# A change to a kernel

A Trainium2 kernel in Tile. Each change is traced through the code before it is run; then its result is given, and at the end why.

## The inputs

The reference program's inputs, by name, type and shape:

~~~text
L0_attn_a_hidden_states: float32 [2, 512, 512]
L0_attn_a_q_codes: int32 [512, 4096]
L0_attn_a_q_scales: float32 [4, 4096]
L0_attn_a_k_codes: int32 [512, 1024]
L0_attn_a_k_scales: float32 [4, 1024]
L0_attn_a_v_codes: int32 [512, 1024]
L0_attn_a_v_scales: float32 [4, 1024]
L0_attn_a_o_codes: int32 [4096, 512]
L0_attn_a_o_scales: float32 [32, 512]
L0_attn_b_Wq: float32 [512, 512]
L0_attn_b_Wk: float32 [512, 128]
L0_attn_b_Wv: float32 [512, 128]
L0_attn_b_Wo: float32 [512, 512]
L0_ffn_gate_w: float32 [8, 512]
L0_ffn_lora_A: float32 [8, 64, 512]
L0_ffn_lora_B: float32 [8, 512, 64]
~~~

## The kernel

This version passes the check below.

~~~python
from contextlib import ExitStack
import numpy as np
import concourse.bass as bass
import concourse.tile as tile
from concourse import mybir
from concourse.bass import ts
from concourse.masks import make_causal_mask, make_identity
from concourse._compat import with_exitstack
F32 = mybir.dt.float32
I32 = mybir.dt.int32
F32R = mybir.dt.float32r
AF = mybir.ActivationFunctionType
ALU = mybir.AluOpType
AX = mybir.AxisListType
PSUM = bass.MemoryType.PSUM
P = 128
B, S, DM = 2, 512, 512
NT = S // P
NC = DM // P
A_NH, A_NKV, A_HD = 32, 8, 128
A_G = A_NH // A_NKV
U = 512
B_NH, B_NKV, B_HD = 32, 8, 16
B_G = B_NH // B_NKV
STRIP = 32
NCH = B_NH // 4
NE, RANK = 8, 64
EPS = 1e-5
MASK = -1e30
@with_exitstack
def kernel_body(
    ctx: ExitStack,
    tc: tile.TileContext,
    x_in: bass.AP,
    q_codes: bass.AP,
    q_scales: bass.AP,
    k_codes: bass.AP,
    k_scales: bass.AP,
    v_codes: bass.AP,
    v_scales: bass.AP,
    o_codes: bass.AP,
    o_scales: bass.AP,
    wq_b: bass.AP,
    wkv_b: bass.AP,
    wo_b: bass.AP,
    gate_w: bass.AP,
    lora_a: bass.AP,
    lora_b: bass.AP,
    rope_a: bass.AP,
    rope_b: bass.AP,
    out: bass.AP,
):
    nc = tc.nc
    const = ctx.enter_context(tc.tile_pool(name="const", bufs=1))
    big = ctx.enter_context(tc.tile_pool(name="big", bufs=2))
    small = ctx.enter_context(tc.tile_pool(name="small", bufs=4))
    x = {}
    def load_x(which):
        for b in range(B):
            xb = big.tile([P, NT, DM], F32, tag="big", name=f"x_{which}_{b}")
            for t in range(NT):
                nc.sync.dma_start(xb[:, t, :], x_in[b, ts(t, P), :])
                x[b, t] = xb[:, t, :]
    load_x("a")
    ident = const.tile([P, P], F32, tag="ident", name="ident")
    make_identity(nc, ident)
    mask = const.tile([P, P], F32, tag="mask", name="mask")
    make_causal_mask(nc, mask, MASK)
    eps = const.tile([P, 1], F32, tag="eps", name="eps")
    nc.gpsimd.memset(eps, EPS)
    order = const.tile([P, NE], F32, tag="order", name="order")
    for e in range(NE):
        nc.gpsimd.memset(order[:, e : e + 1], float(NE - e))
    def norm_transposed(b, which, pool, tag, take=None):
        var = small.tile([P, NT, 2], F32, tag="mv", name=f"mv_{which}_{b}")
        for t in range(NT):
            st = small.tile([P, 6], F32, tag="st", name=f"st_{which}_{b}_{t}")
            nc.vector.bn_stats(st, x[b, t])
            nc.vector.bn_aggr(var[:, t, :], st)
        std = small.tile([P, NT], F32, tag="std", name=f"std_{which}_{b}")
        nc.scalar.activation(std, var[:, :, 1], AF.Sqrt, bias=eps)
        rstd = small.tile([P, NT], F32, tag="rstd", name=f"rstd_{which}_{b}")
        nc.vector.reciprocal(rstd, std)
        xT = None if take else xtp.tile([P, NC, S], F32, tag="xnT", name=f"xnT_{which}_{b}")
        for t in range(NT):
            xn = x[b, t] if take else lnp.tile([P, DM], F32, tag="xn", name=f"xn_{which}_{b}_{t}")
            nc.vector.tensor_scalar(
                xn, x[b, t], var[:, t, 0:1], rstd[:, t : t + 1], ALU.subtract, ALU.mult
            )
            pt = pool.tile([P, NC, P], F32, tag=tag, name=f"pxT_{which}_{b}_{t}")
            for c in range(NC):
                nc.tensor.transpose(pt[:, c, :], xn[:, ts(c, P)], ident)
            if take:
                take(t, pt)
            else:
                nc.scalar.copy(xT[:, :, ts(t, P)], pt)
        return xT
    with ExitStack() as actx:
        wpool = actx.enter_context(tc.tile_pool(name="w", bufs=4))
        wkvp = actx.enter_context(tc.tile_pool(name="wkv", bufs=2))
        xp = actx.enter_context(tc.tile_pool(name="xa", bufs=1))
        kvp = actx.enter_context(tc.tile_pool(name="kv", bufs=4))
        tabs = actx.enter_context(tc.tile_pool(name="tabs", bufs=1))
        rp = actx.enter_context(tc.tile_pool(name="rope", bufs=2))
        qtp = actx.enter_context(tc.tile_pool(name="qT", bufs=4))
        pp = actx.enter_context(tc.tile_pool(name="p", bufs=2))
        ptp = actx.enter_context(tc.tile_pool(name="pT", bufs=2))
        atp = actx.enter_context(tc.tile_pool(name="attnT", bufs=2))
        ps_mm = actx.enter_context(tc.tile_pool(name="ps_mm", bufs=2, space=PSUM))
        ps_sc = actx.enter_context(tc.tile_pool(name="ps_sc", bufs=2, space=PSUM))
        ps_tp = actx.enter_context(tc.tile_pool(name="ps_tp", bufs=2, space=PSUM))
        ps_o = actx.enter_context(tc.tile_pool(name="ps_o", bufs=2, space=PSUM))
        def own_scales(scales, rows, what):
            sc = rp.tile([P, P], F32, tag="own", name=f"rows_{what}")
            nc.sync.dma_start(sc[:rows], scales.rearrange("u (r d) -> (u r) d", d=P))
            tp = ps_tp.tile([P, P], F32, tag="tp", name=f"ps_s_{what}")
            nc.tensor.transpose(tp[:, :rows], sc[:rows], ident[:rows, :rows])
            own = tabs.tile([P, P], F32, tag=f"s{what}", name=f"s_{what}")
            nc.vector.tensor_copy(own[:, :rows], tp[:, :rows])
            return own
        def whole(codes, u, what, pool=wpool):
            cd = big.tile([P, NC * U], I32, tag="big", name=f"codes_{what}_{u}")
            nc.sync.dma_start(cd, codes[u])
            w = pool.tile([P, NC, U], F32R, tag="w", name=f"w_{what}_{u}")
            nc.scalar.activation(w.rearrange("p c n -> p (c n)"), cd, AF.Copy, bias=-8.0)
            return w
        def halves(src, hi, lo):
            nc.scalar.copy(hi, src)
            nc.vector.tensor_tensor(lo, src, hi.bitcast(F32), ALU.subtract)
        own = {
            "k": own_scales(k_scales, 2 * 4 * NC, "k"),
            "v": own_scales(v_scales, 2 * 4 * NC, "v"),
            "q": own_scales(q_scales, 8 * 4 * NC, "q"),
        }
        so = own_scales(o_scales, A_NH * NC, "o")
        tab = tabs.tile([P, 2, S], F32, tag="tab", name="tab")
        nc.sync.dma_start(tab, rope_a)
        tri = tabs.tile([P, S], F32, tag="tri", name="tri")
        nc.gpsimd.memset(tri[:, : S - P], 0.0)
        nc.gpsimd.tensor_copy(tri[:, S - P :], mask)
        xh, xl = {}, {}
        for b in range(B):
            xh[b] = xp.tile([P, NC, S], F32R, tag=f"xh{b}", name=f"xh_{b}")
            xl[b] = xp.tile([P, NC, S], F32R, tag=f"xl{b}", name=f"xl_{b}")
            norm_transposed(
                b, "a", ps_tp, "tp",
                lambda t, pt, b=b: halves(pt, xh[b][:, :, ts(t, P)], xl[b][:, :, ts(t, P)]),
            )
        acc = {b: xp.tile([P, NC, S], F32, tag=f"acc{b}", name=f"acc_{b}") for b in range(B)}
        def projected(kind, w, u, h, b, nm):
            r = rp.tile([P, S], F32, tag=f"r{kind}", name=f"r_{nm}")
            for c in range(NC):
                ps = ps_mm.tile([P, S], F32, tag="mm", name=f"ps_{nm}_{c}")
                nc.tensor.matmul(ps, w[:, c, ts(h, A_HD)], xh[b][:, c, :], start=True, stop=False)
                nc.tensor.matmul(ps, w[:, c, ts(h, A_HD)], xl[b][:, c, :], start=False, stop=True)
                n = (u * NC + c) * 4 + h
                s = own[kind][:, n : n + 1]
                if c == 0:
                    nc.scalar.activation(r, ps, AF.Copy, scale=s)
                else:
                    nc.vector.scalar_tensor_tensor(r, ps, s, r, ALU.mult, ALU.add)
                yield
            return r
        def rotated(dst, kind, w, u, h, b, nm):
            r = yield from projected(kind, w, u, h, b, nm)
            rs = rp.tile([P, S], F32, tag=f"rs{kind}", name=f"rs_{nm}")
            nc.vector.tensor_tensor(rs[0:64], r[64:128], tab[64:128, 1, :], ALU.mult)
            nc.vector.tensor_tensor(rs[64:128], r[0:64], tab[0:64, 1, :], ALU.mult)
            nc.gpsimd.tensor_tensor(r, r, tab[:, 0, :], ALU.mult)
            nc.gpsimd.tensor_tensor(dst, r, rs, ALU.add)
            yield
        def values_of(dst, w, u, h, b, nm):
            r = yield from projected("v", w, u, h, b, nm)
            tp = ps_tp.tile([P, NT, P], F32, tag="tp", name=f"tp_{nm}")
            for t in range(NT):
                nc.tensor.transpose(tp[:, t, :], r[:, ts(t, P)], ident)
            nc.scalar.copy(dst, tp)
            yield
        def softmaxed(prs, qT, kT, nm):
            for i in range(NT):
                n = (i + 1) * P
                if i % 2 == 0:
                    den = small.tile([P, 2], F32, tag="den", name=f"den_{nm}_{i}")
                sc = ps_sc.tile([P, S], F32, tag="sc", name=f"sc_{nm}_{i}")
                nc.tensor.matmul(sc[:, :n], qT[:, ts(i, P)], kT[:, :n], start=True, stop=True)
                nmx = small.tile([P, 1], F32, tag="nmx", name=f"nmx_{nm}_{i}")
                nc.vector.tensor_tensor_reduce(
                    sc[:, :n], sc[:, :n], tri[:, S - n :], -(A_HD**-0.5), 3e38,
                    ALU.add, ALU.min, nmx,
                )
                pr = pp.tile([P, n], F32, tag=f"p{i}", name=f"p_{nm}_{i}")
                nc.scalar.activation(
                    pr, sc[:, :n], AF.Exp, bias=nmx, scale=-1.0,
                    accum_out=den[:, i % 2 : i % 2 + 1],
                )
                prs.append(pr)
                if i % 2:
                    rden = small.tile([P, 2], F32, tag="rden", name=f"rden_{nm}_{i}")
                    nc.vector.reciprocal(rden, den)
                    for j in (i - 1, i):
                        nc.gpsimd.tensor_scalar(
                            prs[j], prs[j], rden[:, j % 2 : j % 2 + 1], 1.0, ALU.mult, ALU.mult
                        )
                yield
        def weighted(ah, al, prs, v, nm):
            pT = ptp.tile([P, NT, S], F32, tag="pT", name=f"pT_{nm}")
            for i in range(NT):
                tp = ps_tp.tile([P, NT, P], F32, tag="tp", name=f"tp_{nm}_{i}")
                for j in range(i + 1):
                    nc.tensor.transpose(tp[:, j, :], prs[i][:, ts(j, P)], ident)
                nc.scalar.copy(pT[:, 0 : i + 1, ts(i, P)], tp[:, 0 : i + 1, :])
                yield
            av = ps_tp.tile([P, S], F32, tag="tp", name=f"av_{nm}")
            for j in range(NT):
                nc.tensor.matmul(
                    av[:, j * P :], v[:, j, :], pT[:, j, j * P :], start=(j == 0), stop=(j == NT - 1)
                )
            halves(av, ah, al)
            yield
        def output(w, h, head, b, ah, al, nm):
            for n in range(NC):
                ps = ps_o.tile([P, S], F32, tag="o", name=f"ps_o_{nm}_{n}")
                nc.tensor.matmul(ps, w[:, h, ts(n, P)], ah, start=True, stop=False)
                nc.tensor.matmul(ps, w[:, h, ts(n, P)], al, start=False, stop=True)
                s, to = so[:, head * NC + n : head * NC + n + 1], acc[b][:, n, :]
                if head == 0:
                    nc.scalar.activation(to, ps, AF.Copy, scale=s)
                elif n == 0:
                    part = rp.tile([P, S], F32, tag="part", name=f"part_{nm}")
                    nc.scalar.activation(part, ps, AF.Copy, scale=s)
                    nc.gpsimd.tensor_tensor(to, to, part, ALU.add)
                else:
                    nc.vector.scalar_tensor_tensor(to, ps, s, to, ALU.mult, ALU.add)
                yield
        def in_turn(*stages):
            stages = list(stages)
            while stages:
                stages = [st for st in stages if next(st, stages) is not stages]
        kTs, vs, wkv = {}, {}, {}
        def keys_values(g):
            u, h = divmod(g, 4)
            if h == 0:
                wkv["k"] = whole(k_codes, u, "k", wkvp)
                wkv["v"] = whole(v_codes, u, "v", wkvp)
            for b in range(B):
                kTs[g, b] = kvp.tile([P, S], F32, tag="kT", name=f"kT_{g}_{b}")
                vs[g, b] = kvp.tile([P, NT, P], F32, tag="v", name=f"v_{g}_{b}")
                yield from rotated(kTs[g, b], "k", wkv["k"], u, h, b, f"k_{g}_{b}")
                yield from values_of(vs[g, b], wkv["v"], u, h, b, f"v_{g}_{b}")
        def some(stage, n):
            for _ in range(n):
                next(stage, None)
                yield
        in_turn(keys_values(0))
        units = [(g, b, h) for g in range(A_NKV) for b in range(B) for h in range(A_G)]
        wq, wo, qTs, prs, ats = {}, {}, {}, {}, {}
        for n in range(len(units) + 4):
            turn = []
            def at(lag):
                if 0 <= n - lag < len(units):
                    g, b, h = units[n - lag]
                    return (g, b, h, f"{g}_{b}_{h}")
            if at(3):
                g, b, h, nm = at(3)
                ats[g, b, h] = [
                    atp.tile([P, S], F32R, tag=f"a{k}", name=f"a{k}_{nm}") for k in "hl"
                ]
                turn.append(weighted(*ats[g, b, h], prs.pop((g, b, h)), vs[g, b], nm))
            if at(0):
                g, b, h, nm = at(0)
                if (b, h) == (0, 0):
                    wq[g] = whole(q_codes, g, "q")
                    wo[g] = whole(o_codes, g, "o")
                    more = keys_values(g + 1) if g + 1 < A_NKV else iter(())
                qTs[g, b, h] = qtp.tile([P, S], F32, tag="qT", name=f"qT_{nm}")
                turn.append(rotated(qTs[g, b, h], "q", wq[g], g, h, b, f"q_{nm}"))
            if at(4):
                g, b, h, nm = at(4)
                turn.append(output(wo[g], h, g * A_G + h, b, *ats.pop((g, b, h)), nm))
            if at(2):
                g, b, h, nm = at(2)
                prs[g, b, h] = []
                turn.append(softmaxed(prs[g, b, h], qTs.pop((g, b, h)), kTs[g, b], nm))
            turn.append(some(more, 3))
            in_turn(*turn)
        load_x("r")
        for b in range(B):
            for t in range(NT):
                tp = ps_tp.tile([P, NC, P], F32, tag="tp", name=f"px_{b}_{t}")
                for n in range(NC):
                    nc.tensor.transpose(tp[:, n, :], acc[b][:, n, ts(t, P)], ident)
                nc.vector.tensor_tensor(
                    x[b, t], x[b, t], tp.rearrange("p n f -> p (n f)"), ALU.add
                )
    xtp = ctx.enter_context(tc.tile_pool(name="xnT", bufs=2))
    lnp = ctx.enter_context(tc.tile_pool(name="ln", bufs=2))
    w2 = ctx.enter_context(tc.tile_pool(name="w2", bufs=1))
    gw = w2.tile([P, NC, NE], F32, tag="gw", name="gw")
    nc.sync.dma_start(gw, gate_w)
    la = w2.tile([P, NC, NE * RANK], F32, tag="la", name="la")
    nc.sync.dma_start(la, lora_a.rearrange("(c p) n -> p c n", p=P))
    lb = w2.tile([P, NC, DM], F32, tag="lb", name="lb")
    nc.sync.dma_start(lb, lora_b.rearrange("(c p) n -> p c n", p=P))
    wq2 = w2.tile([P, NC, DM], F32, tag="wq2", name="wq2")
    nc.sync.dma_start(wq2, wq_b.rearrange("(c p) n -> p c n", p=P))
    wkv2 = w2.tile([P, NC, 256], F32, tag="wkv2", name="wkv2")
    nc.sync.dma_start(wkv2, wkv_b.rearrange("(c p) n -> p c n", p=P))
    wo2 = w2.tile([P, B_G, DM], F32, tag="wo2", name="wo2")
    for kh in range(2):
        for s in range(4):
            nc.sync.dma_start(
                wo2[s * STRIP + kh * B_HD : s * STRIP + (kh + 1) * B_HD, :, :],
                wo_b[ts(kh * 4 + s, B_G * B_HD), :].rearrange("(g d) n -> d g n", d=B_HD),
            )
    tabb = w2.tile([P, NT, 4, B_HD], F32, tag="tabb", name="tabb")
    nc.sync.dma_start(tabb, rope_b)
    tri = w2.tile([P, S], F32, tag="tri", name="tri")
    nc.gpsimd.memset(tri[:, : S - P], 0.0)
    nc.gpsimd.tensor_copy(tri[:, S - P :], mask)
    qpads = [w2.tile([P, B_NH, STRIP], F32, tag=f"qpad{n}", name=f"qpad_{n}") for n in range(NT)]
    kpads = [w2.tile([P, B_NKV, STRIP], F32, tag=f"kpad{n}", name=f"kpad_{n}") for n in range(2)]
    vpads = [
        w2.tile([P, NT, 2, 4, STRIP], F32, tag=f"vpad{n}", name=f"vpad_{n}") for n in range(B)
    ]
    for pad in (*qpads, *kpads, *vpads):
        nc.gpsimd.memset(pad, 0.0)
    for pad in kpads:
        nc.gpsimd.memset(pad[:, :, B_HD : B_HD + 1], -1.0)
    pick = w2.tile([P, NCH, 4, NCH], F32, tag="pick", name="pick")
    nc.gpsimd.memset(pick, 0.0)
    for ch in range(NCH):
        nc.gpsimd.memset(pick[:, ch, :, ch : ch + 1], 1.0)
    temps = ctx.enter_context(tc.tile_pool(name="temps", bufs=4))
    gate = ctx.enter_context(tc.tile_pool(name="gate", bufs=1))
    bp = ctx.enter_context(tc.tile_pool(name="b", bufs=1))
    qtp = ctx.enter_context(tc.tile_pool(name="qT2", bufs=4))
    ptp = ctx.enter_context(tc.tile_pool(name="pT2", bufs=30))
    ps2 = ctx.enter_context(tc.tile_pool(name="ps2", bufs=6, space=PSUM))
    ps_nd = ctx.enter_context(tc.tile_pool(name="ps_nd", bufs=1, space=PSUM))
    def experts(b, which, store):
        xT = norm_transposed(b, which, ps2, "ps")
        nm = f"{which}_{b}"
        def st(tag, n=1):
            return gate.tile([P, NT, n], F32, tag=tag, name=f"{tag}_{nm}")
        def each(a):
            return a.to_broadcast([P, NT, NE])
        lg = ps2.tile([P, NT, NE], F32, tag="ps", name=f"lg_{nm}")
        for t in range(NT):
            for c in range(NC):
                nc.tensor.matmul(
                    lg[:, t, :], xT[:, c, ts(t, P)], gw[:, c, :], start=(c == 0), stop=(c == NC - 1)
                )
        mx, pr, den, rden = st("gmx"), st("gp", NE), st("gden"), st("grden")
        nc.vector.tensor_reduce(mx, lg, AX.X, ALU.max)
        nc.vector.tensor_tensor(pr, lg, each(mx), ALU.subtract)
        nc.scalar.activation(pr, pr, AF.Exp)
        nc.vector.tensor_reduce(den, pr, AX.X, ALU.add)
        nc.vector.reciprocal(rden, den)
        nc.vector.tensor_tensor(pr, pr, each(rden), ALU.mult)
        best, hot = [], []
        left = pr
        for n in range(2):
            m, key, km, oh = st(f"m{n}"), st(f"key{n}", NE), st(f"km{n}"), st(f"oh{n}", NE)
            nc.vector.tensor_reduce(m, left, AX.X, ALU.max)
            nc.vector.tensor_tensor(key, left, each(m), ALU.is_equal)
            nc.vector.tensor_tensor(
                key, key, order.unsqueeze(1).to_broadcast([P, NT, NE]), ALU.mult
            )
            nc.vector.tensor_reduce(km, key, AX.X, ALU.max)
            nc.vector.tensor_tensor(oh, key, each(km), ALU.is_equal)
            best.append(m)
            hot.append(oh)
            if n == 0:
                left = st("left", NE)
                nc.vector.scalar_tensor_tensor(left, oh, -2.0, pr, ALU.mult, ALU.add)
        tot, rtot, w = st("tot"), st("rtot"), st("gw", NE)
        nc.vector.tensor_tensor(tot, best[0], best[1], ALU.add)
        nc.vector.reciprocal(rtot, tot)
        nc.vector.tensor_tensor(w, hot[0], hot[1], ALU.add)
        nc.vector.tensor_tensor(w, w, pr, ALU.mult)
        nc.vector.tensor_tensor(w, w, each(rtot), ALU.mult)
        we = []
        for t in range(NT):
            wt = temps.tile([P, NE, RANK], F32, tag="t", name=f"we_{nm}_{t}")
            nc.gpsimd.tensor_copy(wt, w[:, t, :].unsqueeze(2).to_broadcast([P, NE, RANK]))
            we.append(wt.rearrange("p e r -> p (e r)"))
        hT = xtp.tile([P, NC, S], F32, tag="xnT", name=f"hT_{nm}")
        for er in range(NC):
            ph = ps2.tile([P, S], F32, tag="ps", name=f"ph_{nm}_{er}")
            for c in range(NC):
                nc.tensor.matmul(
                    ph, la[:, c, ts(er, P)], xT[:, c, :], start=(c == 0), stop=(c == NC - 1)
                )
            nc.scalar.copy(hT[:, er, :], ph)
        for er in range(NC):
            tp = ps2.tile([P, NT, P], F32, tag="ps", name=f"wT_{nm}_{er}")
            for t in range(NT):
                nc.tensor.transpose(tp[:, t, :], we[t][:, ts(er, P)], ident)
            nc.vector.tensor_tensor(
                hT[:, er, :], hT[:, er, :], tp.rearrange("p t n -> p (t n)"), ALU.mult
            )
        for t in range(NT):
            py = ps2.tile([P, DM], F32, tag="ps", name=f"py_{nm}_{t}")
            for c in range(NC):
                nc.tensor.matmul(
                    py, hT[:, c, ts(t, P)], lb[:, c, :], start=(c == 0), stop=(c == NC - 1)
                )
            nc.vector.tensor_tensor(x[b, t], x[b, t], py, ALU.add)
            if store:
                nc.sync.dma_start(out[b, ts(t, P), :], x[b, t])
    def rope_heads(pad, ps, nh, t, first, nm):
        hd = B_HD // 2
        src = ps.rearrange("p (h d) -> p h d", d=B_HD)
        rc = temps.tile([P, B_NH, B_HD], F32, tag="t", name=f"rc_{nm}")
        rs = temps.tile([P, B_NH, B_HD], F32, tag="t", name=f"rs_{nm}")
        cos, sin = tabb[:, t, first : first + 1, :], tabb[:, t, first + 1 : first + 2, :]
        nc.vector.tensor_tensor(rc[:, :nh], src, cos.to_broadcast([P, nh, B_HD]), ALU.mult)
        for to, of in ((0, hd), (hd, 0)):
            nc.vector.tensor_tensor(
                rs[:, :nh, to : to + hd],
                src[:, :, of : of + hd],
                sin[:, :, to : to + hd].to_broadcast([P, nh, hd]),
                ALU.mult,
            )
        nc.gpsimd.tensor_tensor(pad[:, :, :B_HD], rc[:, :nh], rs[:, :nh], ALU.add)
    def attention_b(b):
        xT = norm_transposed(b, "b", ps2, "ps")
        kT = bp.tile([P, 2, S], F32, tag="kT", name=f"kT_b_{b}")
        v = vpads[b]
        for t in range(NT):
            nm = f"b_{b}_{t}"
            qpad, kpad = qpads[t], kpads[t % 2]
            pq = ps2.tile([P, DM], F32, tag="ps", name=f"pq_{nm}")
            for c in range(NC):
                nc.tensor.matmul(
                    pq, xT[:, c, ts(t, P)], wq2[:, c, :], start=(c == 0), stop=(c == NC - 1)
                )
            rope_heads(qpad, pq, B_NH, t, 2, f"q{nm}")
            pkv = ps2.tile([P, DM], F32, tag="ps", name=f"pkv_{nm}")
            for c in range(NC):
                nc.tensor.matmul(
                    pkv[:, :256], xT[:, c, ts(t, P)], wkv2[:, c, :], start=(c == 0), stop=(c == NC - 1)
                )
            rope_heads(kpad, pkv[:, 0:128], B_NKV, t, 0, f"k{nm}")
            for kh in range(2):
                nc.scalar.copy(
                    v[:, t, kh, :, kh * B_HD : (kh + 1) * B_HD],
                    pkv[:, 128 + kh * 64 : 192 + kh * 64].rearrange("p (s d) -> p s d", d=B_HD),
                )
            tp = ps2.tile([P, 2, P], F32, tag="ps", name=f"tpk_{nm}")
            kf = kpad.rearrange("p h d -> p (h d)")
            for c in range(2):
                nc.tensor.transpose(tp[:, c, :], kf[:, ts(c, P)], ident)
            nc.scalar.copy(kT[:, :, ts(t, P)], tp)
        def transposed(g, which):
            qT = qtp.tile([P, 2, S], F32, tag="qT", name=f"qT_b_{b}_{g}_{which}")
            for kh in range(2):
                tp = ps2.tile([P, NT, P], F32, tag="ps", name=f"tpq_b_{b}_{g}_{kh}_{which}")
                ch = kh * B_G + g
                for t in range(NT):
                    qf = qpads[t].rearrange("p h d -> p (h d)")
                    nc.tensor.transpose(tp[:, t, :], qf[:, ts(ch, P)], ident)
                nc.scalar.copy(qT[:, kh, :], tp.rearrange("p t q -> p (t q)"))
            return qT
        def maxima(g, qT):
            for i, khs in ((3, (0,)), (3, (1,)), (2, (0,)), (2, (1,)), (1, (0, 1)), (0, (0, 1))):
                n = (i + 1) * P
                for s in range(4):
                    sc = ps2.tile([P, S], F32, tag="ps", name=f"sc_b_{b}_{g}_{i}_{khs[0]}_{s}")
                    for m, kh in enumerate(khs):
                        nc.tensor.matmul(
                            sc[:, m * n : (m + 1) * n],
                            qT[s * STRIP : s * STRIP + B_HD, kh, ts(i, P)],
                            kT[s * STRIP : s * STRIP + B_HD, kh, :n],
                            start=True,
                            stop=True,
                        )
                    for m, kh in enumerate(khs):
                        one = sc[:, m * n : (m + 1) * n]
                        head = (kh * B_G + g) * 4 + s
                        nc.vector.tensor_tensor_reduce(
                            one, one, tri[:, S - n :], 1.0, -3e38, ALU.add, ALU.max,
                            qpads[i][:, head, B_HD : B_HD + 1],
                        )
                    yield
        def probabilities(g, qT, pTs):
            for j, khs in ((0, (0,)), (0, (1,)), (1, (0,)), (1, (1,)), (2, (0, 1)), (3, (0, 1))):
                n = S - j * P
                for s in (2, 3, 0, 1):
                    st = ps2.tile([P, S], F32, tag="ps", name=f"st_b_{b}_{g}_{j}_{khs[0]}_{s}")
                    pT = ptp.tile([P, S], F32, tag="pT", name=f"pT_b_{b}_{g}_{j}_{khs[0]}_{s}")
                    for m, kh in enumerate(khs):
                        nc.tensor.matmul(
                            st[:, m * n : (m + 1) * n],
                            kT[s * STRIP : s * STRIP + B_HD + 1, kh, ts(j, P)],
                            qT[s * STRIP : s * STRIP + B_HD + 1, kh, j * P :],
                            start=True,
                            stop=True,
                        )
                    w = n * len(khs)
                    nc.scalar.activation(pT[:, :w], st[:, :w], AF.Exp)
                    diag = pT[:, :w].rearrange("p (m n) -> p m n", n=n)[:, :, :P]
                    nc.gpsimd.affine_select(
                        diag, diag, [[0, len(khs)], [1, P]], ALU.is_ge, 0.0,
                        base=0, channel_multiplier=-1,
                    )
                    for m, kh in enumerate(khs):
                        pTs[j, kh, s] = pT[:, m * n : (m + 1) * n]
                    yield
        def values(g, pTs, den, num):
            for j in range(NT):
                for kh in range(2):
                    ch = kh * B_G + g
                    first, last = j == kh == 0, j == NT - 1 and kh == 1
                    for s in range(4):
                        nc.tensor.matmul(
                            num[ts(s, STRIP), j * P :], v[:, j, kh, s, :], pTs[j, kh, s],
                            start=first, stop=last,
                        )
                    for s in range(4):
                        nc.tensor.matmul(
                            den[ts(s, STRIP), j * P :],
                            pick[:, ch].rearrange("p r c -> p (r c)"),
                            pTs[j, kh, s],
                            start=first and g == 0,
                            stop=last and g == B_G - 1,
                        )
                    yield
        den = ps_nd.tile([P, S], F32, tag="den", name=f"den_b_{b}")
        oNs = []
        qT = transposed(0, "m")
        for _ in maxima(0, qT):
            pass
        due = iter(())
        for g in range(B_G):
            qT = transposed(g, "p")
            pTs = {}
            steps = [probabilities(g, qT, pTs)]
            if g + 1 < B_G:
                steps.insert(0, maxima(g + 1, transposed(g + 1, "m")))
            n = 0
            while steps:
                for step in list(steps):
                    if next(step, steps) is steps:
                        steps.remove(step)
                n += 1
                if n % 3 == 0:
                    next(due, None)
            for _ in due:
                pass
            num = ps_nd.tile([P, S], F32, tag="num", name=f"num_b_{b}_{g}")
            oN = bp.tile([P, S], F32, tag=f"oN{g}", name=f"oN_b_{b}_{g}")
            def rest(g=g, pTs=pTs, num=num, oN=oN):
                yield from values(g, pTs, den, num)
                nc.scalar.copy(oN, num)
            oNs.append(oN)
            due = rest()
        for _ in due:
            pass
        rden = bp.tile([P, S], F32, tag="rden", name=f"rden_b_{b}")
        nc.vector.reciprocal(rden, den)
        for g in range(B_G):
            rb = temps.tile([P, S], F32, tag="t", name=f"rb_b_{b}_{g}")
            nc.vector.stream_shuffle(rb, rden, [kh * B_G + g for kh in range(2) for _ in range(B_HD)])
            nc.vector.tensor_tensor(oNs[g], oNs[g], rb, ALU.mult)
        for i in range(NT):
            po = ps2.tile([P, DM], F32, tag="ps", name=f"po_{b}_{i}")
            for g in range(B_G):
                nc.tensor.matmul(
                    po, oNs[g][:, ts(i, P)], wo2[:, g, :], start=(g == 0), stop=(g == B_G - 1)
                )
            nc.vector.tensor_tensor(x[b, i], x[b, i], po, ALU.add)
    experts(0, "f1", False)
    attention_b(0)
    experts(1, "f1", False)
    attention_b(1)
    experts(0, "f2", True)
    experts(1, "f2", True)
def _rope_a():
    f4 = np.float32
    inv = (f4(1.0) / f4(10000.0) ** (np.arange(0, A_HD, 2, dtype=f4) / f4(A_HD))).astype(f4)
    f = np.arange(S, dtype=f4)[:, None] * inv[None, :]
    cos, sin = np.cos(f.astype(np.float64)).T, np.sin(f.astype(np.float64)).T
    c, s = np.concatenate([cos, cos]), np.concatenate([sin, -sin])
    return np.ascontiguousarray(np.stack([c, s], axis=1).astype(f4))
def _rope_b():
    f4 = np.float32
    theta, factor, hi, lo, length = f4(500000.0), f4(32.0), f4(4.0), f4(1.0), f4(1024.0)
    idx = np.arange(0, B_HD, 2, dtype=f4) / f4(B_HD)
    freq = (f4(1.0 / (2.0 * np.pi)) * theta ** (-idx)).astype(f4)
    low, high = f4(1.0 / 1024.0), f4(4.0 / 1024.0)
    scaled = np.where(freq < low, freq / factor, freq)
    smooth = np.clip((length * freq - lo) / (hi - lo), f4(0.0), f4(1.0))
    mid = (f4(1.0) - smooth) * (freq / factor) + smooth * freq
    freq = np.where((freq >= low) & (freq <= high), mid, scaled).astype(f4)
    phase = (f4(2.0 * np.pi) * np.arange(S, dtype=f4))[:, None] * freq[None, :]
    cos, sin = np.cos(phase.astype(np.float64)), np.sin(phase.astype(np.float64))
    c, s = np.concatenate([cos, cos], axis=1), np.concatenate([-sin, sin], axis=1)
    scale = B_HD**-0.5
    tab = np.stack([c, s, c * scale, s * scale], axis=1).astype(f4)
    return np.ascontiguousarray(tab.reshape(NT, P, 4, B_HD).transpose(1, 0, 2, 3))
def _codes_in(codes, split):
    a = codes.reshape(NC, P, -1, U)
    if split:
        a = a.reshape(NC, P, -1, 4, A_HD // 2, 2).swapaxes(4, 5)
    return a.reshape(NC, P, -1, U).transpose(2, 1, 0, 3).reshape(-1, P, NC * U)
def _scales_in(scales, split):
    a = scales
    if split:
        a = a.reshape(NC, -1, 4, A_HD // 2, 2).swapaxes(3, 4)
    return a.reshape(NC, -1, U).transpose(1, 0, 2).reshape(-1, NC * U)
def kernel(**inputs):
    import concourse.bacc as _bacc
    from concourse.bass_utils import run_bass_kernel_spmd as _run
    a = {name: np.asarray(v) for name, v in inputs.items()}
    pa, pb, pf = "L0_attn_a_", "L0_attn_b_", "L0_ffn_"
    laid = {"x": a[pa + "hidden_states"]}
    for w in "qkv":
        laid[w + "_codes"] = _codes_in(a[f"{pa}{w}_codes"], w != "v")
        laid[w + "_scales"] = _scales_in(a[f"{pa}{w}_scales"], w != "v")
    laid["o_codes"] = (
        a[pa + "o_codes"].reshape(A_NKV, A_G, P, DM).transpose(0, 2, 1, 3).reshape(A_NKV, P, A_G * DM)
    )
    laid["o_scales"] = a[pa + "o_scales"].reshape(A_NKV, A_G * DM)
    laid["wq_b"] = (
        a[pb + "Wq"].reshape(DM, 2, 4, B_G, B_HD).transpose(0, 1, 3, 2, 4).reshape(DM, DM)
    )
    laid["wkv_b"] = np.concatenate([a[pb + "Wk"], a[pb + "Wv"]], axis=1)
    laid["wo_b"] = a[pb + "Wo"]
    laid["gate_w"] = a[pf + "gate_w"].reshape(NE, NC, P).transpose(2, 1, 0)
    laid["lora_a"] = a[pf + "lora_A"].reshape(NE * RANK, DM).T
    laid["lora_b"] = a[pf + "lora_B"].transpose(0, 2, 1).reshape(NE * RANK, DM)
    laid["rope_a"] = _rope_a()
    laid["rope_b"] = _rope_b()
    nc = _bacc.Bacc("TRN2", target_bir_lowering=False, num_devices=1)
    arrays, args = {}, []
    for name, v in laid.items():
        v = np.ascontiguousarray(v)
        arrays[f"in_{name}_dram"] = v
        args.append(
            nc.dram_tensor(
                f"in_{name}_dram", v.shape, mybir.dt.from_np(v.dtype), kind="ExternalInput"
            ).ap()
        )
    args.append(nc.dram_tensor("out_0_dram", (B, S, DM), F32, kind="ExternalOutput").ap())
    with tile.TileContext(nc) as tc:
        kernel_body(tc, *args)
    r = _run(nc, [arrays], core_ids=[0])
    return r.results[0]["out_0_dram"]
~~~

## The check

Each version is built for the chip and then run in the instruction-level simulator with its race detector on. The run must end, and the outputs must be finite and agree with the reference within bounds. A version can fail by a data race, a semaphore race, a deadlock, NaN or inf, wrong values, a read of memory that it has not written, or a refusal by the build. The simulator fills memory that was never written with NaN and refuses most reads of bytes that still belong to an earlier tile. Tile gives a tile its slot at its first write; tiles of one tag take their slots in the order in which the code first writes them, while other ready work may be reordered; a deadlock over slots is found when the kernel is built. The race detector takes semaphore waits and drains, with what follows from them, as order. Queue order serves between TensorE's matmuls and transposes, except in the row-tile case below; on another engine it does not order a compute instruction's write after an earlier compute instruction's read, whatever the distance. It also counts as data races, when nothing orders them, two engines on one PSUM bank and 32-partition quadrant, reads included; two matmuls from different row tiles of one tiling mode into one bank and quadrant; and two Pool instructions in which different Q7 cores both read or both write the same 16 partitions, the cores being counted from each operand's start partition. A wait on an engine's compute instruction covers its earlier compute instructions. Most reads of SBUF or PSUM bytes last written under another tensor's name are refused, padding included.

## Change 1, to the kernel above

~~~diff
--- before.py
+++ after.py
@@ -293,7 +293,6 @@
                     x[b, t], x[b, t], tp.rearrange("p n f -> p (n f)"), ALU.add
                 )
     xtp = ctx.enter_context(tc.tile_pool(name="xnT", bufs=2))
-    lnp = ctx.enter_context(tc.tile_pool(name="ln", bufs=2))
     w2 = ctx.enter_context(tc.tile_pool(name="w2", bufs=1))
     gw = w2.tile([P, NC, NE], F32, tag="gw", name="gw")
     nc.sync.dma_start(gw, gate_w)
@@ -317,34 +316,62 @@
     tri = w2.tile([P, S], F32, tag="tri", name="tri")
     nc.gpsimd.memset(tri[:, : S - P], 0.0)
     nc.gpsimd.tensor_copy(tri[:, S - P :], mask)
-    qpads = [w2.tile([P, B_NH, STRIP], F32, tag=f"qpad{n}", name=f"qpad_{n}") for n in range(NT)]
+    qpads = {
+        (b, t): w2.tile([P, B_NH, STRIP], F32, tag=f"qpad{b}{t}", name=f"qpad_{b}_{t}")
+        for b in range(B)
+        for t in range(NT)
+    }
     kpads = [w2.tile([P, B_NKV, STRIP], F32, tag=f"kpad{n}", name=f"kpad_{n}") for n in range(2)]
     vpads = [
         w2.tile([P, NT, 2, 4, STRIP], F32, tag=f"vpad{n}", name=f"vpad_{n}") for n in range(B)
     ]
-    for pad in (*qpads, *kpads, *vpads):
+    for pad in (*qpads.values(), *kpads, *vpads):
         nc.gpsimd.memset(pad, 0.0)
     for pad in kpads:
         nc.gpsimd.memset(pad[:, :, B_HD : B_HD + 1], -1.0)
-    pick = w2.tile([P, NCH, 4, NCH], F32, tag="pick", name="pick")
+    pick = w2.tile([P, B * NCH, 2, B * NCH], F32, tag="pick", name="pick")
     nc.gpsimd.memset(pick, 0.0)
-    for ch in range(NCH):
-        nc.gpsimd.memset(pick[:, ch, :, ch : ch + 1], 1.0)
+    for n in range(B * NCH):
+        nc.gpsimd.memset(pick[:, n, :, n : n + 1], 1.0)
     temps = ctx.enter_context(tc.tile_pool(name="temps", bufs=4))
     gate = ctx.enter_context(tc.tile_pool(name="gate", bufs=1))
     bp = ctx.enter_context(tc.tile_pool(name="b", bufs=1))
     qtp = ctx.enter_context(tc.tile_pool(name="qT2", bufs=4))
-    ptp = ctx.enter_context(tc.tile_pool(name="pT2", bufs=30))
-    ps2 = ctx.enter_context(tc.tile_pool(name="ps2", bufs=6, space=PSUM))
+    ptp = ctx.enter_context(tc.tile_pool(name="pT2", bufs=16))
+    ps_sc = ctx.enter_context(tc.tile_pool(name="ps_sc2", bufs=4, space=PSUM))
     ps_nd = ctx.enter_context(tc.tile_pool(name="ps_nd", bufs=1, space=PSUM))
+    ps_x = ctx.enter_context(tc.tile_pool(name="ps_x", bufs=2, space=PSUM))
+    def norm_parts(b, which):
+        var = small.tile([P, NT, 2], F32, tag="mv", name=f"mv_{which}_{b}")
+        for t in range(NT):
+            st = small.tile([P, 6], F32, tag="st", name=f"st_{which}_{b}_{t}")
+            nc.vector.bn_stats(st, x[b, t])
+            nc.vector.bn_aggr(var[:, t, :], st)
+        std = small.tile([P, NT], F32, tag="std", name=f"std_{which}_{b}")
+        nc.scalar.activation(std, var[:, :, 1], AF.Sqrt, bias=eps)
+        rstd = small.tile([P, NT], F32, tag="rstd", name=f"rstd_{which}_{b}")
+        nc.vector.reciprocal(rstd, std)
+        yield
+        xT = xtp.tile([P, NC, S], F32, tag="xnT", name=f"xnT_{which}_{b}")
+        for t in range(NT):
+            xn = temps.tile([P, DM], F32, tag="t", name=f"xn_{which}_{b}_{t}")
+            nc.vector.tensor_scalar(
+                xn, x[b, t], var[:, t, 0:1], rstd[:, t : t + 1], ALU.subtract, ALU.mult
+            )
+            pt = ps_x.tile([P, NC, P], F32, tag="x", name=f"pxT_{which}_{b}_{t}")
+            for c in range(NC):
+                nc.tensor.transpose(pt[:, c, :], xn[:, ts(c, P)], ident)
+            nc.scalar.copy(xT[:, :, ts(t, P)], pt)
+            yield
+        return xT
     def experts(b, which, store):
-        xT = norm_transposed(b, which, ps2, "ps")
+        xT = yield from norm_parts(b, which)
         nm = f"{which}_{b}"
         def st(tag, n=1):
             return gate.tile([P, NT, n], F32, tag=tag, name=f"{tag}_{nm}")
         def each(a):
             return a.to_broadcast([P, NT, NE])
-        lg = ps2.tile([P, NT, NE], F32, tag="ps", name=f"lg_{nm}")
+        lg = ps_x.tile([P, NT, NE], F32, tag="x", name=f"lg_{nm}")
         for t in range(NT):
             for c in range(NC):
                 nc.tensor.matmul(
@@ -357,6 +384,7 @@
         nc.vector.tensor_reduce(den, pr, AX.X, ALU.add)
         nc.vector.reciprocal(rden, den)
         nc.vector.tensor_tensor(pr, pr, each(rden), ALU.mult)
+        yield
         best, hot = [], []
         left = pr
         for n in range(2):
@@ -386,25 +414,30 @@
             we.append(wt.rearrange("p e r -> p (e r)"))
         hT = xtp.tile([P, NC, S], F32, tag="xnT", name=f"hT_{nm}")
         for er in range(NC):
-            ph = ps2.tile([P, S], F32, tag="ps", name=f"ph_{nm}_{er}")
+            ph = ps_x.tile([P, S], F32, tag="x", name=f"ph_{nm}_{er}")
             for c in range(NC):
                 nc.tensor.matmul(
                     ph, la[:, c, ts(er, P)], xT[:, c, :], start=(c == 0), stop=(c == NC - 1)
                 )
+                if c % 2:
+                    yield
             nc.scalar.copy(hT[:, er, :], ph)
         for er in range(NC):
-            tp = ps2.tile([P, NT, P], F32, tag="ps", name=f"wT_{nm}_{er}")
+            tp = ps_x.tile([P, NT, P], F32, tag="x", name=f"wT_{nm}_{er}")
             for t in range(NT):
                 nc.tensor.transpose(tp[:, t, :], we[t][:, ts(er, P)], ident)
             nc.vector.tensor_tensor(
                 hT[:, er, :], hT[:, er, :], tp.rearrange("p t n -> p (t n)"), ALU.mult
             )
+            yield
         for t in range(NT):
-            py = ps2.tile([P, DM], F32, tag="ps", name=f"py_{nm}_{t}")
+            py = ps_x.tile([P, DM], F32, tag="x", name=f"py_{nm}_{t}")
             for c in range(NC):
                 nc.tensor.matmul(
                     py, hT[:, c, ts(t, P)], lb[:, c, :], start=(c == 0), stop=(c == NC - 1)
                 )
+                if c % 2:
+                    yield
             nc.vector.tensor_tensor(x[b, t], x[b, t], py, ALU.add)
             if store:
                 nc.sync.dma_start(out[b, ts(t, P), :], x[b, t])
@@ -423,20 +456,23 @@
                 ALU.mult,
             )
         nc.gpsimd.tensor_tensor(pad[:, :, :B_HD], rc[:, :nh], rs[:, :nh], ALU.add)
-    def attention_b(b):
-        xT = norm_transposed(b, "b", ps2, "ps")
-        kT = bp.tile([P, 2, S], F32, tag="kT", name=f"kT_b_{b}")
+    kTs = {}
+    def projections(b):
+        xT = yield from norm_parts(b, "b")
+        kT = kTs[b] = bp.tile([P, 2, S], F32, tag=f"kT{b}", name=f"kT_b_{b}")
         v = vpads[b]
         for t in range(NT):
             nm = f"b_{b}_{t}"
-            qpad, kpad = qpads[t], kpads[t % 2]
-            pq = ps2.tile([P, DM], F32, tag="ps", name=f"pq_{nm}")
+            kpad = kpads[t % 2]
+            pq = ps_x.tile([P, DM], F32, tag="x", name=f"pq_{nm}")
             for c in range(NC):
                 nc.tensor.matmul(
                     pq, xT[:, c, ts(t, P)], wq2[:, c, :], start=(c == 0), stop=(c == NC - 1)
                 )
-            rope_heads(qpad, pq, B_NH, t, 2, f"q{nm}")
-            pkv = ps2.tile([P, DM], F32, tag="ps", name=f"pkv_{nm}")
+                if c % 2:
+                    yield
+            rope_heads(qpads[b, t], pq, B_NH, t, 2, f"q{nm}")
+            pkv = ps_x.tile([P, DM], F32, tag="x", name=f"pkv_{nm}")
             for c in range(NC):
                 nc.tensor.matmul(
                     pkv[:, :256], xT[:, c, ts(t, P)], wkv2[:, c, :], start=(c == 0), stop=(c == NC - 1)
@@ -447,26 +483,34 @@
                     v[:, t, kh, :, kh * B_HD : (kh + 1) * B_HD],
                     pkv[:, 128 + kh * 64 : 192 + kh * 64].rearrange("p (s d) -> p s d", d=B_HD),
                 )
-            tp = ps2.tile([P, 2, P], F32, tag="ps", name=f"tpk_{nm}")
+            yield
+            tp = ps_x.tile([P, 2, P], F32, tag="x", name=f"tpk_{nm}")
             kf = kpad.rearrange("p h d -> p (h d)")
             for c in range(2):
                 nc.tensor.transpose(tp[:, c, :], kf[:, ts(c, P)], ident)
             nc.scalar.copy(kT[:, :, ts(t, P)], tp)
-        def transposed(g, which):
-            qT = qtp.tile([P, 2, S], F32, tag="qT", name=f"qT_b_{b}_{g}_{which}")
-            for kh in range(2):
-                tp = ps2.tile([P, NT, P], F32, tag="ps", name=f"tpq_b_{b}_{g}_{kh}_{which}")
-                ch = kh * B_G + g
-                for t in range(NT):
-                    qf = qpads[t].rearrange("p h d -> p (h d)")
-                    nc.tensor.transpose(tp[:, t, :], qf[:, ts(ch, P)], ident)
-                nc.scalar.copy(qT[:, kh, :], tp.rearrange("p t q -> p (t q)"))
-            return qT
-        def maxima(g, qT):
+            yield
+    def transposed(b, g, which):
+        qT = qtp.tile([P, 2, S], F32, tag="qT", name=f"qT_b_{b}_{g}_{which}")
+        for kh in range(2):
+            tp = ps_x.tile([P, NT, P], F32, tag="x", name=f"tpq_b_{b}_{g}_{kh}_{which}")
+            ch = kh * B_G + g
+            for t in range(NT):
+                qf = qpads[b, t].rearrange("p h d -> p (h d)")
+                nc.tensor.transpose(tp[:, t, :], qf[:, ts(ch, P)], ident)
+            nc.scalar.copy(qT[:, kh, :], tp.rearrange("p t q -> p (t q)"))
+        return qT
+    items = [(0, 0), (0, 1), (1, 0), (0, 2), (1, 1), (0, 3), (1, 2), (1, 3)]
+    STEPS, LEAD, HELD = 12, 15, 2
+    qTm, qTp, nums, oNs = {}, {}, {}, {}
+    den = ps_nd.tile([P, S], F32, tag="den", name="den_b")
+    def maxima():
+        for b, g in items:
+            qT, kT = qTm.pop((b, g)), kTs[b]
             for i, khs in ((3, (0,)), (3, (1,)), (2, (0,)), (2, (1,)), (1, (0, 1)), (0, (0, 1))):
                 n = (i + 1) * P
                 for s in range(4):
-                    sc = ps2.tile([P, S], F32, tag="ps", name=f"sc_b_{b}_{g}_{i}_{khs[0]}_{s}")
+                    sc = ps_sc.tile([P, S], F32, tag="sc", name=f"sc_b_{b}_{g}_{i}_{khs[0]}_{s}")
                     for m, kh in enumerate(khs):
                         nc.tensor.matmul(
                             sc[:, m * n : (m + 1) * n],
@@ -480,14 +524,18 @@
                         head = (kh * B_G + g) * 4 + s
                         nc.vector.tensor_tensor_reduce(
                             one, one, tri[:, S - n :], 1.0, -3e38, ALU.add, ALU.max,
-                            qpads[i][:, head, B_HD : B_HD + 1],
+                            qpads[b, i][:, head, B_HD : B_HD + 1],
                         )
                     yield
-        def probabilities(g, qT, pTs):
+    due = []
+    def probabilities():
+        for b, g in items:
+            qT, kT = qTp.pop((b, g)), kTs[b]
+            pTs = {}
             for j, khs in ((0, (0,)), (0, (1,)), (1, (0,)), (1, (1,)), (2, (0, 1)), (3, (0, 1))):
                 n = S - j * P
                 for s in (2, 3, 0, 1):
-                    st = ps2.tile([P, S], F32, tag="ps", name=f"st_b_{b}_{g}_{j}_{khs[0]}_{s}")
+                    st = ps_sc.tile([P, S], F32, tag="sc", name=f"st_b_{b}_{g}_{j}_{khs[0]}_{s}")
                     pT = ptp.tile([P, S], F32, tag="pT", name=f"pT_b_{b}_{g}_{j}_{khs[0]}_{s}")
                     for m, kh in enumerate(khs):
                         nc.tensor.matmul(
@@ -506,76 +554,94 @@
                     )
                     for m, kh in enumerate(khs):
                         pTs[j, kh, s] = pT[:, m * n : (m + 1) * n]
+                    if s == 1:
+                        for kh in khs:
+                            pT4 = [pTs.pop((j, kh, r)) for r in range(4)]
+                            due.append(lambda a=(b, g, j, kh, pT4): weighted_b(*a))
+                            due.append(lambda a=(b, g, j, kh, pT4): summed(*a))
                     yield
-        def values(g, pTs, den, num):
-            for j in range(NT):
-                for kh in range(2):
-                    ch = kh * B_G + g
-                    first, last = j == kh == 0, j == NT - 1 and kh == 1
-                    for s in range(4):
-                        nc.tensor.matmul(
-                            num[ts(s, STRIP), j * P :], v[:, j, kh, s, :], pTs[j, kh, s],
-                            start=first, stop=last,
-                        )
-                    for s in range(4):
-                        nc.tensor.matmul(
-                            den[ts(s, STRIP), j * P :],
-                            pick[:, ch].rearrange("p r c -> p (r c)"),
-                            pTs[j, kh, s],
-                            start=first and g == 0,
-                            stop=last and g == B_G - 1,
-                        )
-                    yield
-        den = ps_nd.tile([P, S], F32, tag="den", name=f"den_b_{b}")
-        oNs = []
-        qT = transposed(0, "m")
-        for _ in maxima(0, qT):
-            pass
-        due = iter(())
-        for g in range(B_G):
-            qT = transposed(g, "p")
-            pTs = {}
-            steps = [probabilities(g, qT, pTs)]
-            if g + 1 < B_G:
-                steps.insert(0, maxima(g + 1, transposed(g + 1, "m")))
-            n = 0
-            while steps:
-                for step in list(steps):
-                    if next(step, steps) is steps:
-                        steps.remove(step)
-                n += 1
-                if n % 3 == 0:
-                    next(due, None)
-            for _ in due:
-                pass
-            num = ps_nd.tile([P, S], F32, tag="num", name=f"num_b_{b}_{g}")
-            oN = bp.tile([P, S], F32, tag=f"oN{g}", name=f"oN_b_{b}_{g}")
-            def rest(g=g, pTs=pTs, num=num, oN=oN):
-                yield from values(g, pTs, den, num)
-                nc.scalar.copy(oN, num)
-            oNs.append(oN)
-            due = rest()
-        for _ in due:
-            pass
-        rden = bp.tile([P, S], F32, tag="rden", name=f"rden_b_{b}")
+    def weighted_b(b, g, j, kh, pT):
+        first, last = j == kh == 0, j == NT - 1 and kh == 1
+        if first:
+            nums[b, g] = ps_nd.tile([P, S], F32, tag="num", name=f"num_b_{b}_{g}")
+        for s in range(4):
+            nc.tensor.matmul(
+                nums[b, g][ts(s, STRIP), j * P :], vpads[b][:, j, kh, s, :], pT[s],
+                start=first, stop=last,
+            )
+        if last:
+            oNs[b, g] = bp.tile([P, S], F32, tag=f"oN{b}{g}", name=f"oN_b_{b}_{g}")
+            nc.scalar.copy(oNs[b, g], nums.pop((b, g)))
+    def summed(b, g, j, kh, pT):
+        one = pick[:, b * NCH + kh * B_G + g].rearrange("p r c -> p (r c)")
+        for s in range(4):
+            nc.tensor.matmul(
+                den[ts(s, STRIP), j * P :], one, pT[s],
+                start=j == kh == 0 and (b, g) == items[0],
+                stop=j == NT - 1 and kh == 1 and (b, g) == items[-1],
+            )
+    def output_b(b):
+        rden = temps.tile([P, S], F32, tag="t", name=f"rden_b_{b}")
         nc.vector.reciprocal(rden, den)
+        yield
         for g in range(B_G):
             rb = temps.tile([P, S], F32, tag="t", name=f"rb_b_{b}_{g}")
-            nc.vector.stream_shuffle(rb, rden, [kh * B_G + g for kh in range(2) for _ in range(B_HD)])
-            nc.vector.tensor_tensor(oNs[g], oNs[g], rb, ALU.mult)
+            rows = [b * NCH + kh * B_G + g for kh in range(2) for _ in range(B_HD)]
+            nc.vector.stream_shuffle(rb, rden, rows)
+            nc.vector.tensor_tensor(oNs[b, g], oNs[b, g], rb, ALU.mult)
+            yield
         for i in range(NT):
-            po = ps2.tile([P, DM], F32, tag="ps", name=f"po_{b}_{i}")
+            po = ps_x.tile([P, DM], F32, tag="x", name=f"po_{b}_{i}")
             for g in range(B_G):
                 nc.tensor.matmul(
-                    po, oNs[g][:, ts(i, P)], wo2[:, g, :], start=(g == 0), stop=(g == B_G - 1)
-                )
+                    po, oNs[b, g][:, ts(i, P)], wo2[:, g, :], start=(g == 0), stop=(g == B_G - 1)
+                )
+                if g % 2:
+                    yield
             nc.vector.tensor_tensor(x[b, i], x[b, i], po, ALU.add)
-    experts(0, "f1", False)
-    attention_b(0)
-    experts(1, "f1", False)
-    attention_b(1)
-    experts(0, "f2", True)
-    experts(1, "f2", True)
+    def run(*stages):
+        stages = list(stages)
+        while stages:
+            stages = [st for st in stages if next(st, stages) is not stages]
+    def chain(*stages):
+        for st in stages:
+            yield from st
+    run(experts(0, "f1", False))
+    run(experts(1, "f1", False), projections(0))
+    side = projections(1)
+    ms, ps = maxima(), probabilities()
+    total = len(items) * STEPS
+    col = 0.0
+    for step in range(total + LEAD):
+        for lead in (0, 2):
+            k, at = divmod(step + lead, STEPS)
+            if at == 0 and k < len(items) and (lead or step == 0):
+                qTm[items[k]] = transposed(*items[k], "m")
+        k, at = divmod(step - STEPS, STEPS)
+        if at == 1 and 0 <= k < len(items):
+            qTp[items[k]] = transposed(*items[k], "p")
+        for _ in range(2):
+            if step < total:
+                next(ms)
+            if LEAD <= step:
+                next(ps)
+        col += 4 / 3
+        while col >= 1:
+            col -= 1
+            if len(due) > HELD:
+                due.pop(0)()
+        if len(due) > 16:
+            due.pop(0)()
+        for _ in range(2):
+            next(side, None)
+        if step == LEAD + 6 * STEPS + 2:
+            while due:
+                due.pop(0)()
+            run(side)
+            side = chain(output_b(0), experts(0, "f2", True))
+    while due:
+        due.pop(0)()
+    run(side, chain(output_b(1), experts(1, "f2", True)))
 def _rope_a():
     f4 = np.float32
     inv = (f4(1.0) / f4(10000.0) ** (np.arange(0, A_HD, 2, dtype=f4) / f4(A_HD))).astype(f4)
~~~

### Trace

1. The hunks, in order.
 - Pool `ln` goes; `xtp` stays at `bufs=2`, tag `xnT`.
 - `qpads` becomes eight tiles keyed `(b, t)`; `pick` becomes `[P, 16, 2, 16]`.
 - `pT2` goes from 30 to 16 buffers. PSUM `ps2` (6) becomes `ps_sc2` (4, tag `sc`) and `ps_x` (2, tag `x`); `ps_nd` keeps `den` and `num`.
 - `norm_parts` is a generator: `xn` in `temps` tag `t`, `pt` in `ps_x`.
 - `experts` and `projections` become generators with yields, all their PSUM tiles in tag `x`; `kT` is one tile per b.
 - `transposed`, `maxima`, `probabilities`, `weighted_b` and `summed` run over `items`, with a queue `due`.
 - One `den` serves both b; `output_b` places `rden` in `temps`.
 - A driver interleaves the generators: `run(experts(0, "f1", False))`, then `run(experts(1, "f1", False), projections(0))`, then the main loop.

2. Space. PSUM has 4 + 2 + 2 = 8 banks. SBUF in the second phase, in KiB per partition: const about 1, `big` 16, `small` about 1, `xnT` 16, `w2` about 83 (eight `qpads` of 4 KiB included), `temps` 8, gate about 1, `b` 24, `qT2` 16, `pT2` 32. That is about 198, under the roughly 208 usable stated by the Trainium skill (SBUF). There is no refusal for space.

3. `pick` and `den`. `pick[:, n]` gives 2×16 = 32 stationary columns with ones at c = n and c = 16 + n, so rows n and n + 16 of each strip receive the sum. `rows = [b * NCH + kh * B_G + g ...]` lies in 0..15 and has 32 entries. The first item's j = 0 matmul starts the group with all 512 columns in each of the four quadrants. The indices agree.

4. `run(experts(0, "f1", False))` is alone. `xnT` holds xT_f1_0 and hT_f1_0, two of two. Tag `t` holds the xn tiles, then four `we` tiles. Tag `x` is opened one at a time. It runs through, and all of these slots are released.

5. `run(experts(1, ...), projections(0))` alternates one step of each generator; call them e and p. Both spend five yields in `norm_parts`. First writes under tag `xnT` come as xT_f1_1 (e, round 2), then xT_b_0 (p, round 2). With `bufs=2` both slots are taken. Question: where does `hT = xtp.tile([P, NC, S], F32, tag="xnT", name=f"hT_{nm}")` of e go?

6. The rounds by hand after the norms:
 - Round 6: e writes `lg` and its softmax; p opens pq_0 with c = 0, 1.
 - Round 7: e makes the four `we` tiles and opens ph_0; p finishes the matmuls of pq_0.
 - Round 8: e finishes the matmuls of ph_0; p runs `rope_heads(qpads[b, t], pq, ...)` and opens pkv_0.
 - Round 9: e emits `nc.scalar.copy(hT[:, er, :], ph)` for ph_0, which is hT's first write, and opens ph_1; p opens tpk_0.
 - Round 10: e finishes ph_1; p opens pq_1. Round 11: e copies ph_1 and opens ph_2.
 
 Tag `x` is therefore first written in the order lg, pq_0, ph_0, pkv_0, ph_1, tpk_0, pq_1, ph_2, and so on.

7. What can free an `xnT` slot for hT_f1_1? xT_f1_1 is read by all four `ph` groups, so it is released only after the matmuls of ph_3. xT_b_0 is read by `pq` and `pkv` for all t, so only after pkv_3. Both need `x` tiles written later than ph_0 and ph_1.
 The `x` tag has two slots. ph_0 cannot be released before its copy into hT, which has no slot. If pq_0 and pkv_0 drained, ph_1 would take the other slot, and its copy also needs hT. Then tpk_0, pq_1 and ph_2 have no slot. Neither ph_3 nor pkv_3 is reached, so xT_f1_1 and xT_b_0 stay. The circle closes: hT waits for an xT, the xT for later `x` tiles, those for ph_0, and ph_0 for hT.

8. Can reordering escape? Other ready work may move, but first writes within a tag keep code order, so ph_1 comes ahead of tpk_0 and pq_1. pkv_3 needs many more first writes behind ph_1. No order permitted within the tag frees a slot.

9. Tag `t` in the same stretch. Step 7 granted that pq_0 drains; that needs correction. Round 7 first writes four `we` tiles in `temps`, `bufs=4`, and they are read last by the transposes of `wT`, after ph_3. In round 8 `rope_heads` needs `rc` and `rs` under the same tag, first written after the `we` tiles. They find no slot, so pq_0 keeps its bank while ph_0 holds the other. The stop is met even earlier, and it would stand if `xnT` had a third buffer: ph_0 would pass, then pkv_0 would take that bank and wait for its own `rc`, while `wT` needs a bank. Either circle suffices alone.

10. The main loop. At step 15 + 72 + 2 = 89, `ps` has advanced 2 × 75 = 150 times: six items of 24, plus six strips of item 6. So (0, 0) to (0, 3) are complete and flushed, and `output_b(0)` has its sums. But `nc.vector.reciprocal(rden, den)` reads all 128 rows while row 8 + 3 of (1, 3), kh = 0, is still 0, because every `summed` matmul adds zeros there until item 7. That gives infinities in rows that the shuffle does not pick. A synchronised read in the middle of a group is allowed by the Trainium skill (PSUM). This would be a second concern, met only when the kernel runs.

11. The remaining new accesses. `qpads[b, t]` are all zeroed by `for pad in (*qpads.values(), ...)` before use. `weighted_b` keeps one `num` open at a time, since items are processed in order. `tensor_tensor_reduce` and the row-tile matmuls into `sc` keep their form, with four strips in separate tiles. A block of `pT` needs four strips, or eight for two blocks, against 16 buffers with `due` drained steadily; nothing here comes before steps 7 and 9.

12. Weighing. The slot cycles in `temps`, `ps_x` and `xnT` arise in the second `run` call, hold on every schedule that keeps first-write order within a tag, and are found when the kernel is built. The possible infinity of step 10 comes later, in execution. The forecast is a deadlock over tile slots at build.

Verdict before the run: it deadlocks (chance of passing: 3 in 100).

### Result

The version deadlocked.

~~~text
DeadlockException: Deadlock detected!
Tile rc_qb_0_0_8222 (needed by I-8224, InstTensorTensor from kernel.py::450) is waiting for a slot of tag 't' of pool 'temps' (bufs=4); all of that tag's slots are held by we_f1_1_0_8206, we_f1_1_1_8208, we_f1_1_2_8210, we_f1_1_3_8212.
Tile pkv_b_0_0_8228 (needed by I-8229, InstMatmult from kernel.py::477) is waiting for a slot of tag 'x' of pool 'ps_x' (bufs=2); all of that tag's slots are held by ph_f1_1_0_8215, pq_b_0_0_8175.
Tile hT_f1_1_8214 (needed by I-8241, InstTensorCopy from kernel.py::424) is waiting for a slot of tag 'xnT' of pool 'xnT' (bufs=2); all of that tag's slots are held by xnT_b_0_8090, xnT_f1_1_8081.
If the tiles on a line above must be live at the same time, raise bufs= for their tag or give some of them another tag.
  line 712, in kernel: with tile.TileContext(nc) as tc:
~~~

## Trying a fix

Steps 7 and 9 found it: rc_qb_0_0_8222 lacks a slot of tag 't' (bufs=4, four we_f1_1 tiles); pkv_b_0_0_8228 waits on ph_f1_1_0_8215 and pq_b_0_0_8175 (bufs=2); hT_f1_1_8214 on both xnT (bufs=2). Needed: short-lived weight tiles and a third xnT buffer.

~~~diff
--- before.py
+++ after.py
@@ -293,5 +293,5 @@
                     x[b, t], x[b, t], tp.rearrange("p n f -> p (n f)"), ALU.add
                 )
-    xtp = ctx.enter_context(tc.tile_pool(name="xnT", bufs=2))
+    xtp = ctx.enter_context(tc.tile_pool(name="xnT", bufs=3))
     w2 = ctx.enter_context(tc.tile_pool(name="w2", bufs=1))
     gw = w2.tile([P, NC, NE], F32, tag="gw", name="gw")
@@ -331,8 +331,8 @@
         nc.gpsimd.memset(pad[:, :, B_HD : B_HD + 1], -1.0)
     pick = w2.tile([P, B * NCH, 2, B * NCH], F32, tag="pick", name="pick")
-    nc.gpsimd.memset(pick, 0.0)
+    nc.gpsimd.memset(pick, 1e-30)
     for n in range(B * NCH):
         nc.gpsimd.memset(pick[:, n, :, n : n + 1], 1.0)
-    temps = ctx.enter_context(tc.tile_pool(name="temps", bufs=4))
+    temps = ctx.enter_context(tc.tile_pool(name="temps", bufs=3))
     gate = ctx.enter_context(tc.tile_pool(name="gate", bufs=1))
     bp = ctx.enter_context(tc.tile_pool(name="b", bufs=1))
@@ -408,9 +408,4 @@
         nc.vector.tensor_tensor(w, w, pr, ALU.mult)
         nc.vector.tensor_tensor(w, w, each(rtot), ALU.mult)
-        we = []
-        for t in range(NT):
-            wt = temps.tile([P, NE, RANK], F32, tag="t", name=f"we_{nm}_{t}")
-            nc.gpsimd.tensor_copy(wt, w[:, t, :].unsqueeze(2).to_broadcast([P, NE, RANK]))
-            we.append(wt.rearrange("p e r -> p (e r)"))
         hT = xtp.tile([P, NC, S], F32, tag="xnT", name=f"hT_{nm}")
         for er in range(NC):
@@ -424,7 +419,12 @@
             nc.scalar.copy(hT[:, er, :], ph)
         for er in range(NC):
+            wt = temps.tile([P, NT, 2, RANK], F32, tag="t", name=f"we_{nm}_{er}")
+            for t in range(NT):
+                nc.gpsimd.tensor_copy(
+                    wt[:, t], w[:, t, ts(er, 2)].unsqueeze(2).to_broadcast([P, 2, RANK])
+                )
             tp = ps_x.tile([P, NT, P], F32, tag="x", name=f"wT_{nm}_{er}")
             for t in range(NT):
-                nc.tensor.transpose(tp[:, t, :], we[t][:, ts(er, P)], ident)
+                nc.tensor.transpose(tp[:, t, :], wt[:, t].rearrange("p e r -> p (e r)"), ident)
             nc.vector.tensor_tensor(
                 hT[:, er, :], hT[:, er, :], tp.rearrange("p t n -> p (t n)"), ALU.mult
~~~

Each weight tile now lives within one stage step, so tag t needs two slots of three; xnT needs three, tag x two. SBUF becomes about 198 + 8 - 2 = 204 KiB, under 208. Filling pick with 1e-30 keeps the early reciprocal of step 10 finite without moving the sums noticeably. The remaining risks are the read of den inside its open group and an untested main loop. Chance of passing: 77 in 100.

The patched version stopped with an error in the simulator.

~~~text
RuntimeError: Attempt to read from psum tensor den_b_7860 but that data is in the middle of an accumulation group. 
~~~

### A second try, on top of the first

The slot deadlock is gone; a fault that it hid shows. The message refuses a read of den_b_7860 inside an accumulation group. `summed` starts that group at items[0] and stops it only at items[-1], (1, 3), but the driver starts output_b(0) at step 89, when six of eight items are complete. So `nc.vector.reciprocal(rden, den)` reads an open group; the change set it off by sharing one `den` between both b. The repair here closes the group before the read and keeps the sums of (1, 0) and (1, 1) held in it. Ending it at items[5], (0, 3), copying it to SBUF and opening another for items 6 and 7 does both; output_b(1) adds the two. `num` closes before its copy already.

~~~diff
--- before.py
+++ after.py
@@ -504,5 +504,5 @@
     STEPS, LEAD, HELD = 12, 15, 2
     qTm, qTp, nums, oNs = {}, {}, {}, {}
-    den = ps_nd.tile([P, S], F32, tag="den", name="den_b")
+    dens, sums = [], []
     def maxima():
         for b, g in items:
@@ -575,13 +575,22 @@
     def summed(b, g, j, kh, pT):
         one = pick[:, b * NCH + kh * B_G + g].rearrange("p r c -> p (r c)")
+        first = j == kh == 0 and (b, g) in (items[0], items[6])
+        last = j == NT - 1 and kh == 1 and (b, g) in (items[5], items[-1])
+        if first:
+            dens.append(ps_nd.tile([P, S], F32, tag="den", name=f"den_b_{len(dens)}"))
         for s in range(4):
             nc.tensor.matmul(
-                den[ts(s, STRIP), j * P :], one, pT[s],
-                start=j == kh == 0 and (b, g) == items[0],
-                stop=j == NT - 1 and kh == 1 and (b, g) == items[-1],
-            )
+                dens[-1][ts(s, STRIP), j * P :], one, pT[s], start=first, stop=last
+            )
+        if last and (b, g) == items[5]:
+            sums.append(bp.tile([P, S], F32, tag="kT0", name="sums_b"))
+            nc.vector.tensor_copy(sums[0], dens[0])
     def output_b(b):
         rden = temps.tile([P, S], F32, tag="t", name=f"rden_b_{b}")
-        nc.vector.reciprocal(rden, den)
+        if b == 0:
+            nc.vector.reciprocal(rden, sums[0])
+        else:
+            nc.vector.tensor_tensor(rden, sums[0], dens[1], ALU.add)
+            nc.vector.reciprocal(rden, rden)
         yield
         for g in range(B_G):
~~~

Each den group is now stopped before any read. The saved sums take no new space: they use the slot of kT0, whose last reader, item (0, 3), is issued before its final `summed`. The second den waits for the copy, which depends on nothing later. Item 6 restarts all 512 columns in four quadrants, and both parts together hold every row of b = 1. A race or wrong value in the late interleaving remains possible. Chance of passing: 87 in 100.

The patched version passed the check.

The run confirms the split of `den`: each group is closed before its read. It does not show that `pick` at 1e-30 or `temps` at 3 buffers was needed, since no run tested either alone, and it says nothing of a chip, where the patched version was not run. The patch cures both faults and keeps the interleaving; it gives up the single `den` for a copy and an add. "starts output_b(0) at step 89" is off by one: step 89 assigns it to `side`, and its first `next` comes at step 90.

## Why change 1 failed

The deciding rule for the deadlock: a slot goes out at the first write, in code order within a tag (both from the setup), and it returns only when its readers are done. In the passing kernel `experts` and `attention_b` were written one after the other, so the `we` tiles and `hT` were finished with before `rope_heads` asked for `rc` and `rs`.

The second fault has a rule of its own, which the simulator's refusal shows: for matmuls issued as these `den` matmuls are, the simulator does not let the PSUM data be read between the matmul with `start=True` and the one with `stop=True`. A synchronised read there is allowed on hardware by the Trainium skill (PSUM), so only the check objects to it. Before the change each `attention_b(b)` had its own `den`, opened at g = 0 and closed at `g == B_G - 1`, and `for _ in due` emptied the queue before `nc.vector.reciprocal(rden, den)`.

On a chip. The build stops while the instructions are being ordered, so no program exists and nothing reaches a chip.

The trace in hindsight. Steps 5, 6, 7 and 9 decided the first fault. Step 9 matters most for a repair, since it shows that a third `xnT` buffer alone would not do.

Step 10 pointed at the line where the second fault lay, and its count holds: 75 steps of two make 150, six items of 24 plus six. It took the hardware's rule for the simulator's, though: the read in the middle of a group, which it let pass, is what the check refused. The infinities that it feared appeared in no run, because `pick` was already filled with 1e-30 when the main loop was first simulated. Whether the check would have objected to them stays open.

To carry over. When two stages that ran one after the other become interleaved generators, list for each shared pool tag the tiles still unread at every yield, and check that none of them waits for a later tile, of the same tag or of another, which cannot get its slot before they are released. For this check, see also that no PSUM data is read while its accumulation group is open.
